# A change to a kernel

A Trainium2 kernel in raw Bass. Each change is traced through the code before it is run; then its result is given, and at the end why.

## The inputs

The reference program's inputs, by name, type and shape:

~~~text
L0_attn_x: float32 [1, 2048, 128]
L0_attn_q_w: float32 [128, 128]
L0_attn_k_w: float32 [128, 128]
L0_attn_v_w: float32 [128, 128]
L0_attn_o_w: float32 [128, 128]
L0_attn_o_b: float32 [128]
L0_attn_unity_scale: float32 []
L0_ffn_W_exp: float32 [128, 512]
L0_ffn_b_exp: float32 [512]
L0_ffn_up_weights: float32 [9, 256, 2, 2]
L0_ffn_up_bias: float32 [512]
L0_ffn_down_weights: float32 [9, 256, 2, 2]
L0_ffn_W_con: float32 [512, 128]
L0_ffn_b_con: float32 [128]
L0_ffn_down_bias: float32 [128]
~~~

## The kernel

This version passes the check below. Parts that the changes do not touch are left out, as marked.

~~~python
from contextlib import ExitStack
import numpy as np
import concourse.bass as bass
from concourse import mybir
F32 = mybir.dt.float32
I32 = mybir.dt.int32
BF16 = mybir.dt.bfloat16
ACT = mybir.ActivationFunctionType
ALU = mybir.AluOpType
AX = mybir.AxisListType
P = 128
S = 2048
NT = S // P
QB = 512
NB = S // QB
TB = QB // P
HID = 512
NC = HID // P
STAGES = 9
NH = 16
D = 8
G = 4
NG = NH // G
STRIDE = 4
LOCAL = 8
KEYS = S // STRIDE
NCH = KEYS // P
PARTS = 3
PROD = PARTS * PARTS * D
ROWS = PROD + PARTS
UPN = NC * (2 ** STAGES // NC * 2 - 2)
DNN = 24 + 2 ** STAGES * 2 - 8
SLOT_LOADS = 2 * PARTS + 3
W = 64
WIN = 3 * (W + 2 * LOCAL) // 4
WSTEP = 3 * W // 4
PADK = 3 * LOCAL // 4
LK = 3 * S // 4 + 32
TK = 3 * P // 4
TWIN = TK + 2 * PADK
BW = (TB - 1) * TK + P
VC = 32
BIG = -1.0e30
EPS = 1e-5
SAFE = 40.0
SC = 2 * QB
NSTEP = 10
def program(nc, x, q_w, k_w, v_w, o_w, o_b, unity, w_exp_t, b_exp, up_near, up_far, up_b, dn_w, w_con, b_con, dn_b,
# ... lines 49 to 52 left out
    with ctx:
        def sb(name, shape, dt=F32):
            return ctx.enter_context(nc.sbuf_tensor(name, shape, dt))
        def sem(name):
            return ctx.enter_context(nc.semaphore(name))
        q_st = nc.dram_tensor("q_parts", [NB, PARTS, P, QB], BF16, kind="Internal").ap()
        ks_st = nc.dram_tensor("k_strided_parts", [NCH, PARTS, P, P], BF16, kind="Internal").ap()
        kl_st = nc.dram_tensor("k_local_parts", [PARTS, P, LK], BF16, kind="Internal").ap()
        m_st = nc.dram_tensor("neg_max_by_query", [PARTS, NB, NH * TB, P], BF16, kind="Internal").ap()
        v_st = nc.dram_tensor("v_local_by_key", [LK, NH * VC], F32, kind="Internal").ap()
        X = sb("resid", [P, NT, P])
        N_MASKS = 2
        XN = sb("xnorm", [P, 2, TB, P])
        XT = sb("xnorm_t", [P, QB])
        GH = sb("gelu_h", [P, NC, QB])
        UPW = sb("up_folded", [P, HID])
        WT = sb("w_exp_t_sb", [P, NC, P])
        WUP = sb("up_near_sb", [P, UPN])
        WUF = sb("up_far_sb", [P, HID])
        WDN = sb("down_stages_sb", [P, DNN])
        DNW = sb("down_folded", [P, NC, P])
        WCON = sb("w_con_sb", [P, NC, P])
        ARENA = sb("probs_all", [P, 10 * SC])
        BEX = sb("b_exp_sb", [P, NC])
        UBC = sb("up_bias_sb", [P, NC])
        BUP = sb("bias_up", [P, NC])
        ONE = sb("ones", [P, P])
        YB = sb("ffn_bias", [P, 2, P])
        OBB = sb("o_bias", [P, P])
        STAT = sb("stats", [P, NT, 6])
        MV = sb("mean_var", [P, NT, 2])
        VE = sb("var_eps", [P, NT])
        RS = sb("rstd", [P, NT])
        ID = sb("ident_sb", [P, P])
        IDB = sb("identb_sb", [P, P], BF16)
        MK = sb("mask_k_sb", [P, P])
        MQ = sb("mask_q_sb", [P, NT, WIN], BF16)
        QW = sb("q_w_sb", [P, P])
        KW = sb("k_w_sb", [P, P])
        VW = sb("v_w_sb", [P, P])
        OW = sb("o_w_sb", [P, P])
        UN = sb("unity_sb", [P, 1])
        SG = sb("sigm", [P, 4])
        QK = [ARENA[:, o:o + 2 * QB] for o in (0, 2 * QB)]
        QKR = ARENA[:, 4 * QB:6 * QB]
        QKP = [ARENA[:, o:o + 3 * QB].bitcast(BF16).rearrange("p (i s) -> p i s", i=PARTS) for o in (6 * QB, 9 * QB)]
        SOF, LOF = QB, QB + P
        VN = sb("v_block", [P, 2, 3, NH, VC])
        VS = sb("v_strided", [P, NCH, NH, VC])
        ZR = sb("zeros", [LK - PADK - 3 * S // 4, NH * VC])
        ZB = sb("zerosb", [P, LK - PADK - 3 * S // 4], BF16)
        XN2 = sb("xnorm2", [P, TB, P])
        XT2 = sb("xnorm2_t", [P, QB])
        XTR = sb("xnorm2_t_by_key", [P, QB])
        RSN = sb("rstd_tmp", [P, NT])
        SQ = sb("squares", [P, 2 * QB], BF16)
        HS = sb("head_sel_sb", [P, 32], BF16)
        NM = sb("norms", [64, NB])
        NX = sb("norms_max", [64, 1])
        FLT = sb("bound_row", [1, 64])
        FLP = sb("bound_products", [1, NH + 1])
        FLAG = sb("bounded", [1, 1], mybir.dt.int32)
        KS = sb("k_strided", [ROWS, NCH, NH, P], BF16)
        QS = sb("q_slots", [ROWS, NG, G, QB], BF16)
        KL = sb("k_local", [ROWS, NG, G, BW], BF16)
        VL = sb("v_local", [P, NG, TB, G, VC])
        PE_ = ARENA[:, 0:8 * SC].rearrange("p (a h c q) -> p a h c q", a=2, h=G, c=2)
        PL = ARENA[:, 8 * SC:10 * SC].rearrange("p (h t q) -> p h t q", h=G, t=TB)
        OS = sb("o_sb", [P, QB])
        RD = sb("rden", [P, TB, G])
        CT = sb("ctx_rows", [P, TB, P])
        CTT = sb("ctx_t", [P, QB])
        MXS = sb("max_strided", [P, NH, TB])
        MXL = sb("max_local", [P, NH, TB])
        MX = sb("neg_max", [P, NH, TB])
        MT = sb("neg_max_t", [NH * TB, P])
        MR = sb("neg_max_rest", [NH * TB, P])
        MP = sb("neg_max_parts", [NH * TB, PARTS, P], BF16)
        PS = ctx.enter_context(nc.psum_tensor("ps", [P, 8, 512], F32))
        ld_x = [sem(f"ld_x{b}") for b in range(2)]
        ld_up = sem("ld_up")
        ld_uf = sem("ld_uf")
        ld_wt = sem("ld_wt")
        ld_dn = sem("ld_dn")
        ld_un = sem("ld_un")
# ... lines 138 to 144 left out
        up_fold = sem("up_fold")
        dn_fold = sem("dn_fold")
        upw_ps = sem("upw_ps")
        upw_sb = sem("upw_sb")
        dnw_ps = sem("dnw_ps")
        dnw_sb = sem("dnw_sb")
        ld_id = sem("ld_id")
        ld_wc = sem("ld_wc")
        bup_ps = sem("bup_ps")
        ln_step = sem("ln_step")
        xn_ready = sem("xn_ready")
        xt_ps = sem("xt_ps")
        xt_ready = sem("xt_ready")
# ... lines 158 to 175 left out
        sig = sem("sig")
# ... lines 177 to 206 left out
        bup_set = sem("bup_set")
        obias_added = sem("obias_added")
        def levels(n, at):
            out, size = [], n
            while size <= NC * HID:
                out.append(ARENA[:, at:at + size])
                at += size
                size *= 2
            return out
        UPB = [WUP[:, 0:2 * NC]] + levels(4 * NC, 0)
        DNB = [WDN[:, 0:2 * NC]] + levels(4 * NC, 2 * NC * HID)
        block = ctx.enter_context(nc.Block())
        @block.sync
        def _(sp):
            sp.dma_start(WUP[:, :], up_near).then_inc(ld_up, 16)
            sp.dma_start(X[:, 0:TB, :], x_t[:, 0:TB, :]).then_inc(ld_x[0], 16)
            sp.dma_start(WDN[:, :], dn_w).then_inc(ld_dn, 16)
            sp.dma_start(X[:, TB:NT, :], x_t[:, TB:NT, :]).then_inc(ld_x[1], 16)
            sp.dma_start(WCON[:, :, :], w_con.rearrange("(c p) d -> p c d", p=P)).then_inc(ld_wc, 16)
            sp.dma_start(QW[:, :], q_w).then_inc(ld_c, 16)
            sp.dma_start(KW[:, :], k_w).then_inc(ld_c, 16)
            sp.dma_start(VW[:, :], v_w).then_inc(ld_c, 16)
# ... lines 229 to 239 left out
            for a, n in ((0, PADK), (PADK + 3 * S // 4, LK - PADK - 3 * S // 4)):
                sp.dma_start(kl_st[:, :, a:a + n].rearrange("j p k -> p j k"),
                             ZB[:, None, 0:n].to_broadcast([P, PARTS, n])).then_inc(pads_out, 16)
                sp.dma_start(v_st[a:a + n, :], ZR[0:n, :]).then_inc(pads_out, 16)
            sp.wait_ge(pads_out, 16 * 6)
            def load_strided(b):
                sp.wait_ge(ks_out[b], 16)
                src = bass.AP(ks_st.tensor, ks_st.offset + b * PARTS * P * P,
                              [[0, PARTS], [NH * P, PARTS * D], [1, NH * P]])
                sp.dma_start(KS[0:PROD, b, :, :].rearrange("r h k -> r (h k)"), src).then_inc(ld_ks[b], 16)
            def load_q(it, g, done):
                for i in range(PARTS):
                    src = bass.AP(q_st.tensor, q_st.offset + (it * PARTS + i) * P * QB + G * g * QB,
                                  [[0, PARTS], [NH * QB, D], [1, G * QB]])
                    rows = slice(i * PARTS * D, (i + 1) * PARTS * D)
                    sp.dma_start(QS[rows, g, :, :].rearrange("r h s -> r (h s)"), src).then_inc(done, 16)
            def load_k(it, g, done):
                keys = kl_st.rearrange("j (d h) s -> (j d) h s", h=NH)[:, G * g:G * (g + 1), it * 3 * P:it * 3 * P + BW]
                for i in range(PARTS):
                    sp.dma_start(KL[i * PARTS * D:(i + 1) * PARTS * D, g, :, :], keys).then_inc(done, 16)
            def load_max(it, g, done):
                sp.dma_start(QS[PROD:ROWS, g, :, :],
                             m_st[:, it, G * g * TB:(G * g + G) * TB, :].rearrange("i (h t) c -> i h (t c)", h=G)
                             ).then_inc(done, 16)
            def load_ones(it, g):
                hs = slice(G * g, G * g + G)
                sp.dma_start(KL[PROD:ROWS, g, :, :], ones_l[:, hs, it * 3 * P:it * 3 * P + BW]).then_inc(ld_q[g], 16)
            def load_v(it, g):
                src = bass.AP(v_st.tensor, v_st.offset + it * 3 * P * NH * VC + G * g * VC,
                              [[NH * VC, TWIN], [TK * NH * VC, TB], [1, G * VC]])
                sp.dma_start(VL[0:TWIN, g, :, :, :].rearrange("p t h c -> p t (h c)"), src).then_inc(ld_q[g], 16)
# ... lines 271 to 341 left out
        def _(pool):
            pool.memset(ZR[:, :], 0.0).then_inc(zero_set, 1)
            pool.memset(ZB[:, :], 0.0).then_inc(zero_set, 1)
            pool.memset(VL[:, :, :, :, :].rearrange("p g w h c -> p (g w h c)"), 0.0).then_inc(vl_zero, 1)
            pool.memset(VN[:, :, :, :, :], 0.0).then_inc(v_zero, 1)
            pool.memset(VS[:, :, :, :], 0.0).then_inc(v_zero, 1)
            pool.wait_ge(v_zero, 2)
            pool.memset(VN[:, :, :, :, D:D + 1], 1.0).then_inc(v_ones, 1)
            pool.memset(VS[:, :, :, D:D + 1], 1.0).then_inc(v_ones, 1)
            for b in range(NB):
                pool.wait_ge(qk_ready, 3 * b + 3)
                if b:
                    pool.wait_ge(nm_ps, b)
                pool.tensor_tensor(SQ[:, :], QK[b % 2], QK[b % 2], ALU.mult).then_inc(sq_done, 1)
        @block.tensor
        def _(pe):
            def transpose_block(b):
                pe.wait_ge(xn_ready, b + 1)
                if b:
                    pe.wait_ge(xt_ready, b)
                for t in range(TB):
                    mm = pe.transpose(PS[:, 0, t * P:(t + 1) * P], XN[:, b % 2, t, :], ID[:, :])
                mm.then_inc(xt_ps, 1)
            def ffn_up(b, chunks=range(NC)):
                pe.wait_ge(xt_ready, b + 1)
                if 2 <= b < NB:
                    pe.wait_ge(qk_ready, 3 * (b - 1))
                    pe.wait_ge(v_ready, 2 * (b - 1))
                for c in chunks:
                    if b % NB:
                        pe.wait_ge(g_ready, NC * (b - 1) + c + 1)
                    pe.matmul(PS[:, 1 + c, :], UPW[:, c * P:(c + 1) * P], XT[:, :], start=True, stop=True).then_inc(h_ps, 1)
            pe.wait_ge(one_set, 1)
            pe.wait_ge(ld_uf, 16 * NC)
            for r in range(NC):
                mm = pe.matmul(PS[:, (6, 7, 4, 5)[r], :], ONE[32 * r:32 * r + 1, :], WUF[32 * r:32 * r + 1, :], start=True, stop=True)
            mm.then_inc(wbc, 1)
            pe.wait_ge(ld_wt, 16)
            for c in range(NC):
                pe.wait_ge(up_fold, STAGES - 2 + c + 1)
                mm = pe.matmul(PS[:, 1, :], WT[:, c, :], UPB[-1][:, c * HID:(c + 1) * HID], start=(c == 0), stop=(c == NC - 1))
            mm.then_inc(upw_ps, 1)
            pe.wait_ge(ld_un, 16 * 3)
            for j in range(NC):
                for c in range(NC):
                    mm = pe.matmul(PS[:, 7, j:j + 1], UPB[-1][:, c * HID + j * P:c * HID + (j + 1) * P], BEX[:, c:c + 1],
                                   start=(c == 0), stop=(c == NC - 1))
            mm.then_inc(bup_ps, 1)
            pe.wait_ge(ld_id, 16)
            transpose_block(0)
            pe.wait_ge(upw_sb, 1)
            ffn_up(0)
            pe.wait_ge(dn_fold, STAGES - 1)
            pe.wait_ge(ld_wc, 16)
            for j in range(NC):
                for c in range(NC):
                    mm = pe.matmul(PS[:, 6, j * P:(j + 1) * P], DNB[-1][:, c * HID + j * P:c * HID + (j + 1) * P], WCON[:, c, :],
                                   start=(c == 0), stop=(c == NC - 1))
            mm.then_inc(dnw_ps, 1)
            def ffn_down(b):
                if b == 0:
                    pe.wait_ge(dnw_sb, 1)
                pe.wait_ge(g_ready, NC * (b + 1))
                if b % NB:
                    pe.wait_ge(y_done, b)
                for t in range(TB):
                    for c in range(NC):
                        mm = pe.matmul(PS[:, 5, t * P:(t + 1) * P], GH[:, c, t * P:(t + 1) * P], DNW[:, c, :],
                                       start=(c == 0), stop=(c == NC - 1))
                mm.then_inc(y_ps, 1)
            def turn_rows(b):
                pe.wait_ge(qx_ready, b + 1)
                if b:
                    pe.wait_ge(qtr_ready, b)
                for t in range(TB):
                    mm = pe.transpose(PS[:, 6, t * P:(t + 1) * P], XN2[:, t, :], ID[:, :])
                mm.then_inc(qt_ps, 1)
            def qkv(b):
                pe.wait_ge(qt_ready, b + 1)
                if b:
                    pe.wait_ge(qk_ready, 3 * b)
                    pe.wait_ge(v_ready, 2 * b)
                pe.matmul(PS[:, 1, :], QW[:, :], XT2[:, :], start=True, stop=True).then_inc(qkv_ps, 1)
                pe.wait_ge(qtr_ready, b + 1)
                pe.matmul(PS[:, 2, :], KW[:, :], XTR[:, :], start=True, stop=True).then_inc(qkv_ps, 1)
                for t in range(TB):
                    mm = pe.matmul(PS[:, 3, t * P:(t + 1) * P], XTR[:, t * P:(t + 1) * P], VW[:, :], start=True, stop=True)
                mm.then_inc(qkv_ps, 1)
            def norm_sums(b):
                pe.wait_ge(sq_done, b + 1)
                if b:
                    pe.wait_ge(nm_step, b)
                for c in range(2):
                    mm = pe.matmul(PS[32 * c:32 * c + 32, 7, :], HS[:, :], SQ[:, QB * c:QB * (c + 1)], start=True, stop=True,
                                   skip_group_check=True)
                mm.then_inc(nm_ps, 1)
# ... lines 438 to 527 left out
            def values_local(it, g):
                n = NG * it + g
                pe.wait_ge(pl_ready, 2 * n + 2)
                for t in range(TB):
                    for h in range(G):
                        mm = pe.matmul(PS[VC * h:VC * (h + 1), 6, t * P:(t + 1) * P], VL[:, g, t, h, :],
                                       PL[:, h, t, :], start=False, stop=True, skip_group_check=True)
                mm.then_inc(o_ps, 1)
            def turn(it, g):
                n = NG * it + g
                pe.wait_ge(o_sb, n + 1)
                if n:
                    pe.wait_ge(o_ctx, n)
                if g == 0 and it:
                    pe.wait_ge(x2_done, it)
                for t in range(TB):
                    mm = pe.transpose(PS[:, 7, t * P:(t + 1) * P], OS[:, t * P:(t + 1) * P], ID[:, :])
                mm.then_inc(ot_ps, 1)
            def ctx_turn(it):
                pe.wait_ge(o_ctx, NG * (it + 1))
                for t in range(TB):
                    mm = pe.transpose(PS[:, 7, t * P:(t + 1) * P], CT[:, t, :], ID[:, :])
                mm.then_inc(ct_ps, 1)
            def project(it):
                pe.wait_ge(ct_sb, it + 1)
                for t in range(TB):
                    mm = pe.matmul(PS[:, 7, t * P:(t + 1) * P], CTT[:, t * P:(t + 1) * P], OW[:, :], start=True, stop=True)
                mm.then_inc(op_ps, 1)
# ... lines 556 to 595 left out
        def _(act):
            for r in range(NC):
                act.dma_start(WUF[32 * r:32 * r + 1, :], up_far[r:r + 1, :]).then_inc(ld_uf, 16)
            act.dma_start(WT[:, :, :], w_exp_t.rearrange("(c p) d -> p c d", p=P)).then_inc(ld_wt, 16)
            act.dma_start(UN[:, :], unity[None, :].partition_broadcast(P).rearrange("p a b -> p (a b)")).then_inc(ld_un, 16)
            act.dma_start(BEX[:, :], b_exp).then_inc(ld_un, 16)
            act.dma_start(UBC[:, :], up_b).then_inc(ld_un, 16)
            act.dma_start(ID[:, :], ident).then_inc(ld_id, 16)
            act.wait_ge(ld_un, 16 * 3)
            act.activation(SG[:, 0:1], UN[:, :], ACT.Exp, scale=-1.0).then_inc(sig, 1)
            def operand(b):
                act.wait_ge(xt_ps, b + 1)
                if b:
                    act.wait_ge(h_ps, NC * b)
                act.activation(XT[:, :], PS[:, 0, :], ACT.Copy).then_inc(xt_ready, 1)
            def gelu(b):
                for c in range(NC):
                    act.wait_ge(h_ps, NC * b + c + 1)
                    if b and c == 0:
                        act.wait_ge(y_ps, b)
                    if b == 0 and c == 0:
                        act.wait_ge(bup_set, 1)
                    act.activation(GH[:, c, :], PS[:, 1 + c, :], ACT.Gelu, bias=BUP[:, c:c + 1]).then_inc(g_ready, 1)
            def qkv(b):
                q, sk, lk = QK[b % 2][:, 0:QB], QK[b % 2][:, SOF:LOF], QK[b % 2][:, LOF:2 * QB]
                act.wait_ge(qt_ps, b + 1)
                if b:
                    act.wait_ge(qkv_ps, 3 * b)
                act.activation(XT2[:, :], PS[:, 6, :], ACT.Copy).then_inc(qt_ready, 1)
                xs = PS[:, 6, :].rearrange("p (a r) -> p a r", r=STRIDE)
                act.activation(XTR[:, 0:P], xs[:, :, 0], ACT.Copy).then_inc(qtr_part, 1)
                act.activation(XTR[:, P:QB].rearrange("p (a r) -> p a r", r=STRIDE - 1), xs[:, :, 1:STRIDE],
                               ACT.Copy).then_inc(qtr_ready, 1)
                act.wait_ge(qkv_ps, 3 * b + 1)
                if b >= 2:
                    act.wait_ge(split, 4 * (b - 1))
                    act.wait_ge(sq_done, b - 1)
                act.activation(q, PS[:, 1, :], ACT.Copy, scale=SG[:, 2:3]).then_inc(qk_ready, 1)
                act.wait_ge(qkv_ps, 3 * b + 2)
                act.activation(sk, PS[:, 2, 0:P], ACT.Copy).then_inc(qk_ready, 1)
                act.activation(lk, PS[:, 2, P:QB], ACT.Copy).then_inc(qk_ready, 1)
                act.wait_ge(qkv_ps, 3 * b + 3)
                if b >= 2:
                    act.wait_ge(v_out[b - 2], 16)
                act.activation(VN[:, b % 2, :, :, 0:D], PS[:, 3, P:QB].rearrange("p (t h d) -> p t h d", t=3, d=D),
                               ACT.Copy).then_inc(v_ready, 1)
                act.activation(VS[:, b, :, 0:D], PS[:, 3, 0:P].rearrange("p (h d) -> p h d", d=D),
                               ACT.Copy).then_inc(v_ready, 1)
                act.wait_ge(v_ready, 2 * b + 1)
                act.dma_start(v_st[PADK + 3 * P * b:PADK + 3 * P * (b + 1), :].rearrange("(t p) c -> p t c", p=P),
                              VN[:, b % 2].rearrange("p t h c -> p t (h c)")).then_inc(v_out[b], 16)
            act.wait_ge(sig, 3)
            act.activation(SG[:, 3:4], SG[:, 0:1], ACT.Gelu).then_inc(sig, 1)
            act.wait_ge(upw_ps, 1)
            act.activation(UPW[:, :], PS[:, 1, :], ACT.Copy).then_inc(upw_sb, 1)
            operand(0)
            for b in range(NB + 1):
                if b < NB:
                    gelu(b)
                if b == 0:
                    act.wait_ge(dnw_ps, 1)
                    act.activation(DNW[:, :, :].rearrange("p c d -> p (c d)"), PS[:, 6, :], ACT.Copy).then_inc(dnw_sb, 1)
                if b < NB - 1:
                    operand(b + 1)
                if b == 1:
                    act.wait_ge(v_ones, 2)
                if b >= 1:
                    qkv(b - 1)
            act.wait_ge(sig, 4)
            act.activation(SG[:, 3:4], SG[:, 0:1], ACT.Exp).then_inc(sig, 1)
            for b in range(NB):
                act.wait_ge(ks_out[b], 16)
            for b in range(NB):
# ... lines 669 to 671 left out
            for it in range(NB):
                for g in range(NG):
                    u = NG * it + g
                    for s in range(NSTEP):
# ... lines 676 to 678 left out
                        if s < 8:
                            pair, h = s // G, s % G
                            if u and h == 0:
                                act.wait_ge(pv_half, 2 * (u - 1) + pair + 1)
                            act.activation(PE_[:, pair, h, :, :], PS[:, b0:b0 + 2, :], ACT.Exp).then_inc(p_ready, 1)
                        else:
                            if u:
                                act.wait_ge(o_ps, u)
                            h = 2 * (s - 8)
                            act.activation(PL[:, h:h + 2, :, :].rearrange("p h t q -> p h (t q)"),
                                           PS[:, b0:b0 + 2, :], ACT.Exp).then_inc(p_ready, 1)
            act.wait_ge(sig, 5)
            act.activation(SG[:, 3:4], SG[:, 0:1], ACT.Gelu).then_inc(sig, 1)
            operand(NB)
            for b in range(NB, 2 * NB):
                gelu(b)
# ... lines 695 to 697 left out
        def _(dve):
            lnc = [0]
            def ln_link(ins):
                lnc[0] += 1
                ins.then_inc(ln_step, 1)
            def ln_next(ins):
                ln_link(ins)
                dve.wait_ge(ln_step, lnc[0])
            def moments(a, n):
                for t in range(a, a + n):
                    ln_link(dve.bn_stats(STAT[:, t, :], X[:, t, :]))
                dve.wait_ge(ln_step, lnc[0])
                for t in range(a, a + n):
                    ln_link(dve.bn_aggr(MV[:, t, :], STAT[:, t, :]))
                dve.wait_ge(ln_step, lnc[0])
            def rstd(a, n):
                v, y, z = VE[:, a:a + n], RS[:, a:a + n], RSN[:, a:a + n]
                ln_next(dve.tensor_scalar(v, MV[:, a:a + n, 1], EPS, None, ALU.add))
                ln_next(dve.tensor_scalar(z.bitcast(I32), v.bitcast(I32), 1, None, ALU.logical_shift_right))
                ln_next(dve.tensor_scalar(y.bitcast(I32), z.bitcast(I32), -1.0, float(0x5F3759DF), ALU.mult, ALU.add))
                for _ in range(3):
                    ln_next(dve.scalar_tensor_tensor(z, y, -0.5, y, ALU.mult, ALU.mult))
                    ln_next(dve.tensor_tensor(z, z, v, ALU.mult))
                    ln_next(dve.scalar_tensor_tensor(y, z, 1.5, y, ALU.add, ALU.mult))
            def layernorm(a, n):
                moments(a, n)
                rstd(a, n)
            def normalize(b, xn, done):
                if done is xn_ready:
                    xn = xn[:, b % 2]
                for t in range(TB):
                    i = (b % NB) * TB + t
                    ins = dve.tensor_scalar(xn[:, t, :], X[:, i, :], MV[:, i, 0:1], RS[:, i:i + 1], ALU.subtract, ALU.mult)
                ins.then_inc(done, 1)
            def add_bias(b):
                ts = slice((b % NB) * TB, (b % NB) * TB + TB)
                dve.wait_ge(xn_ready, b + 1)
                bias = YB[:, 0:1, :].to_broadcast([P, TB, P])
                dve.scalar_tensor_tensor(X[:, ts, :], bias, 0.5, X[:, ts, :], ALU.mult, ALU.add).then_inc(r_ready, 1)
            dve.memset(ONE[:, :], 1.0).then_inc(one_set, 1)
            dve.wait_ge(ld_un, 16 * 3)
            dve.wait_ge(sig, 1)
            dve.tensor_scalar(SG[:, 1:2], SG[:, 0:1], float(np.sqrt(D)), float(np.sqrt(D)), ALU.mult, ALU.add).then_inc(sig, 1)
            dve.wait_ge(sig, 2)
            dve.reciprocal(SG[:, 2:3], SG[:, 1:2]).then_inc(sig, 1)
            def widen(new, old, w, m, done):
                v = new.rearrange("p (m h s) -> p m h s", m=m, h=2)
                o = old.rearrange("p (m s) -> p m s", m=m)[:, :, None, :].to_broadcast(list(v.shape))
                dve.tensor_tensor(v, o, w, ALU.mult).then_inc(done, 1)
            dve.wait_ge(ld_up, 16)
            at = 2 * NC
            for st in range(1, STAGES - 2):
                n = NC * 2 ** (st + 1)
                w = WUP[:, at:at + n].rearrange("p (m h s) -> p m h s", m=NC, h=2)
                widen(UPB[st], UPB[st - 1], w, NC, up_fold)
                dve.wait_ge(up_fold, st)
                at += n
            dve.wait_ge(wbc, 1)
            widen(UPB[STAGES - 2], UPB[STAGES - 3], PS[:, 6:8, :].rearrange("p a (m h s) -> p (a m) h s", m=2, h=2), NC, up_fold)
            dve.wait_ge(up_fold, STAGES - 2)
            for c in range(NC):
                widen(UPB[STAGES - 1][:, c * HID:(c + 1) * HID], UPB[STAGES - 2][:, c * HID // 2:(c + 1) * HID // 2],
                      PS[:, 4 + c // 2, :].rearrange("p (m h s) -> p m h s", m=1, h=2), 1, up_fold)
            dve.wait_ge(ld_x[0], 16)
            layernorm(0, TB)
            normalize(0, XN, xn_ready)
            def lengthen(st, w, at, n):
                new, old = DNB[st], DNB[st - 1]
                m = n // 2
                o = old.rearrange("p (c m) -> p c m", c=NC)[:, :, :, None].to_broadcast([P, NC, m, 2])
                dve.tensor_tensor(new.rearrange("p (c m h) -> p c m h", c=NC, h=2), o, w, ALU.mult).then_inc(dn_fold, 1)
                dve.wait_ge(dn_fold, st)
            dve.wait_ge(ld_dn, 16)
            lengthen(1, WDN[:, 2 * NC:6 * NC].rearrange("p (c m h) -> p c m h", c=NC, h=2), 2 * NC, 4)
            at = 6 * NC
            for st in range(2, STAGES):
                n = 2 ** (st + 1)
                w = WDN[:, at:at + n].rearrange("p (m h) -> p m h", h=2)[:, None, :, :].to_broadcast([P, NC, n // 2, 2])
                lengthen(st, w, at, n)
                at += n
            dve.wait_ge(bup_ps, 1)
            dve.tensor_tensor(BUP[:, :], PS[:, 7, 0:NC], UBC[:, :], ALU.add).then_inc(bup_set, 1)
            dve.wait_ge(ld_x[1], 16)
            layernorm(TB, NT - TB)
            normalize(1, XN, xn_ready)
            dve.wait_ge(ld_c, 16 * 11)
            dve.tensor_tensor(YB[:, 0, :], YB[:, 0, :], YB[:, 1, :], ALU.add).then_inc(r_ready, 1)
            dve.wait_ge(r_ready, 1)
            def ffn_ahead(b):
                dve.wait_ge(xt_ps, b)
                normalize(b + 1, XN, xn_ready)
            def ffn_sum(b):
                add_bias(b)
                dve.wait_ge(r_ready, b + 2)
                dve.wait_ge(y_ps, b + 1)
                ts = slice((b % NB) * TB, (b % NB) * TB + TB)
                dve.scalar_tensor_tensor(X[:, ts, :], PS[:, 5, :].rearrange("p (t d) -> p t d", t=TB), 0.5, X[:, ts, :],
                                         ALU.mult, ALU.add).then_inc(y_done, 1)
            def split_block(b):
                dve.wait_ge(qk_ready, 3 * b + 3)
# ... lines 798 to 809 left out
            def norms(b):
                dve.wait_ge(nm_ps, b + 1)
                dve.tensor_reduce(NM[:, b:b + 1], PS[0:64, 7, :], AX.X, ALU.max).then_inc(nm_step, 1)
            for b in range(NB):
                ffn_sum(b)
# ... lines 815 to 828 left out
            dve.wait_ge(nm_step, NB)
            dve.tensor_reduce(NX[:, :], NM[:, :], AX.X, ALU.max).then_inc(nm_step, 1)
            dve.wait_ge(bt_ps, 1)
            dve.tensor_copy(FLT[:, :], PS[0:1, 7, 0:64]).then_inc(nm_step, 1)
            dve.wait_ge(nm_step, NB + 2)
            dve.tensor_tensor(FLP[:, 0:NH], FLT[:, 0:NH], FLT[:, 32:32 + NH], ALU.mult).then_inc(nm_step, 1)
            dve.wait_ge(nm_step, NB + 3)
            dve.tensor_reduce(FLP[:, NH:NH + 1], FLP[:, 0:NH], AX.X, ALU.max).then_inc(nm_step, 1)
# ... lines 837 to 885 left out
            def finish_block(it):
                ts = slice(it * TB, it * TB + TB)
                dve.tensor_tensor(X[:, ts, :], X[:, ts, :], OBB[:, None, :].to_broadcast([P, TB, P]), ALU.add).then_inc(obias_added, 1)
                dve.wait_ge(ct_ps, it + 1)
                dve.tensor_copy(CTT[:, :], PS[:, 7, :]).then_inc(ct_sb, 1)
                dve.wait_ge(obias_added, it + 1)
                dve.wait_ge(op_ps, it + 1)
                dve.tensor_tensor(X[:, ts, :], PS[:, 7, :].rearrange("p (t d) -> p t d", t=TB), X[:, ts, :],
                                  ALU.add).then_inc(x2_done, 1)
            def mask_local(it, g):
                n = NG * it + g
                for c in range(2):
                    dve.wait_ge(p_ready, NSTEP * n + 9 + c)
                    pl = PL[:, 2 * c:2 * c + 2, :, :].rearrange("p h t q -> p (h t) q")
                    dve.scalar_tensor_tensor(pl, pl, 3.0e38, MK[:, None, :].to_broadcast([P, 2 * TB, P]), ALU.min,
                                             ALU.mult).then_inc(pl_ready, 1)
# ... lines 902 to 927 left out
def constants():
# ... lines 929 to 932 left out
    far = np.abs(rel[:, None] - q[None, :]) > LOCAL
# ... lines 934 to 945 left out
    return {
        "ident": np.eye(P, dtype=np.float32), "identb": np.eye(P).astype(bf),
        "mask_k": mask_k.astype(np.float32), "mask_q": mq.astype(bf), "head_sel": np.tile(np.eye(NH, 32), (D, 1)).astype(bf),
        "ones_s": np.ones((PARTS, NCH, NH, P)).astype(bf), "ones_l": ones_l.astype(bf),
        "zeros_q": np.zeros((PARTS, NB, NH * TB, P)).astype(bf),
    }
def up_layout(w):
    w = w.reshape(STAGES, HID // 2, 2, 2)
    p, c, h = (np.arange(n).reshape(sh) for n, sh in ((P, (P, 1, 1, 1)), (NC, (1, NC, 1, 1)), (2, (1, 1, 2, 1))))
    near = []
    for st in range(STAGES - 2):
        s = np.arange(2 ** st)
        pair = (c * 2 ** (6 - st) + (p >> (st + 1))) * 2 ** st + s
        near.append(w[st][pair, h, (p >> st) & 1].reshape(P, -1))
    c, s = np.arange(NC)[:, None, None], np.arange(P)
    seven = w[STAGES - 2][(c >> 1) * P + s, h[0], c & 1]
    eight = w[STAGES - 1].transpose(2, 1, 0)
    return np.concatenate(near, 1), np.concatenate([seven.reshape(2, HID), eight.reshape(2, HID)])
def down_layout(w):
    w = w.reshape(STAGES, HID // 2, 2, 2)
    p, c, h = np.arange(P)[:, None, None], np.arange(NC)[:, None], np.arange(2)
    out = [w[STAGES - 1][(c & 1) * P + p, c >> 1, h].reshape(P, -1)]
    c4, h8 = np.arange(NC)[:, None, None], np.arange(2)[:, None]
    out.append(w[STAGES - 2][h8 * P + p[..., None], c4 & 1, h].reshape(P, -1))
    for st in range(STAGES - 3, -1, -1):
        hi = np.arange(2 ** (8 - st))[:, None]
        out.append(w[st][hi * 2 ** st + (p & (2 ** st - 1)), (p >> st) & 1, h].reshape(P, -1))
    return np.concatenate(out, 1)
_INS = ["L0_attn_x", "L0_attn_q_w", "L0_attn_k_w", "L0_attn_v_w", "L0_attn_o_w", "L0_attn_o_b", "L0_attn_unity_scale",
        "L0_ffn_W_exp", "L0_ffn_b_exp", "L0_ffn_up_weights", "L0_ffn_up_far", "L0_ffn_up_bias", "L0_ffn_down_weights", "L0_ffn_W_con",
        "L0_ffn_b_con", "L0_ffn_down_bias"]
def kernel(**inputs):
# ... lines 978 to 993 left out
    for name, a in arrays.items():
        args.append(nc.dram_tensor(name, a.shape, mybir.dt.from_np(a.dtype), kind="ExternalInput").ap())
    args.append(nc.dram_tensor("out", (1, S, P), F32, kind="ExternalOutput").ap())
# ... lines 997 to 1000 left out
~~~

## The check

Each version is built for the chip and then run in the instruction-level simulator with its race detector on. The run must end, and the outputs must be finite and agree with the reference within bounds. A version can fail by a data race, a semaphore race, a deadlock, NaN or inf, wrong values, a read of memory that it has not written, or a refusal by the build. The simulator fills memory that was never written with NaN and refuses most reads of bytes that still belong to an earlier tile.

## Change 1, to the kernel above

~~~diff
--- before.py
+++ after.py
@@ -29,7 +29,8 @@
 PROD = PARTS * PARTS * D
 ROWS = PROD + PARTS
 UPN = NC * (2 ** STAGES // NC * 2 - 2)
-DNN = 24 + 2 ** STAGES * 2 - 8
+MIX = 2 * NC
+NEAR = 2 * MIX + UPN
 SLOT_LOADS = 2 * PARTS + 3
 W = 64
 WIN = 3 * (W + 2 * LOCAL) // 4
@@ -67,21 +68,24 @@
         GH = sb("gelu_h", [P, NC, QB])
         UPW = sb("up_folded", [P, HID])
         WT = sb("w_exp_t_sb", [P, NC, P])
-        WUP = sb("up_near_sb", [P, UPN])
+        WUP = sb("up_near_sb", [P, NEAR])
         WUF = sb("up_far_sb", [P, HID])
-        WDN = sb("down_stages_sb", [P, DNN])
+        WDN = sb("down_near_sb", [P, NEAR])
         DNW = sb("down_folded", [P, NC, P])
         WCON = sb("w_con_sb", [P, NC, P])
         ARENA = sb("probs_all", [P, 10 * SC])
         BEX = sb("b_exp_sb", [P, NC])
         UBC = sb("up_bias_sb", [P, NC])
         BUP = sb("bias_up", [P, NC])
+        KUP = sb("up_mix", [P, NC, NC])
+        KDN = sb("down_mix", [P, NC, NC])
+        KU = sb("up_mixed", [P, NC, NC])
+        XB = sb("minus_mean_rstd", [P, TB])
         ONE = sb("ones", [P, P])
         YB = sb("ffn_bias", [P, 2, P])
         OBB = sb("o_bias", [P, P])
         STAT = sb("stats", [P, NT, 6])
         MV = sb("mean_var", [P, NT, 2])
-        VE = sb("var_eps", [P, NT])
         RS = sb("rstd", [P, NT])
         ID = sb("ident_sb", [P, P])
         IDB = sb("identb_sb", [P, P], BF16)
@@ -104,7 +108,6 @@
         XN2 = sb("xnorm2", [P, TB, P])
         XT2 = sb("xnorm2_t", [P, QB])
         XTR = sb("xnorm2_t_by_key", [P, QB])
-        RSN = sb("rstd_tmp", [P, NT])
         SQ = sb("squares", [P, 2 * QB], BF16)
         HS = sb("head_sel_sb", [P, 32], BF16)
         NM = sb("norms", [64, NB])
@@ -151,6 +154,15 @@
         ld_id = sem("ld_id")
         ld_wc = sem("ld_wc")
         bup_ps = sem("bup_ps")
+        bup_step = sem("bup_step")
+        ld_bx = sem("ld_bx")
+        up_mix = sem("up_mix")
+        dn_mix = sem("dn_mix")
+        wc_mix = sem("wc_mix")
+        mv_ready = sem("mv_ready")
+        rs_ready = sem("rs_ready")
+        xb_ready = sem("xb_ready")
+        table = sem("table")
         ln_step = sem("ln_step")
         xn_ready = sem("xn_ready")
         xt_ps = sem("xt_ps")
@@ -213,16 +225,17 @@
                 at += size
                 size *= 2
             return out
-        UPB = [WUP[:, 0:2 * NC]] + levels(4 * NC, 0)
-        DNB = [WDN[:, 0:2 * NC]] + levels(4 * NC, 2 * NC * HID)
+        UPB = [WUP[:, 2 * MIX:2 * MIX + 2 * NC]] + levels(4 * NC, 0)
+        WCM = ARENA[:, 2 * NC * HID:3 * NC * HID].rearrange("p (o j d) -> p o j d", o=NC, j=NC)
+        DNB = [WDN[:, 2 * MIX:2 * MIX + 2 * NC]] + levels(4 * NC, 3 * NC * HID)[:STAGES - 3]
         block = ctx.enter_context(nc.Block())
         @block.sync
         def _(sp):
-            sp.dma_start(WUP[:, :], up_near).then_inc(ld_up, 16)
             sp.dma_start(X[:, 0:TB, :], x_t[:, 0:TB, :]).then_inc(ld_x[0], 16)
             sp.dma_start(WDN[:, :], dn_w).then_inc(ld_dn, 16)
+            sp.dma_start(WUP[:, :], up_near).then_inc(ld_up, 16)
+            sp.dma_start(WCON[:, :, :], w_con.rearrange("(c p) d -> p c d", p=P)).then_inc(ld_wc, 16)
             sp.dma_start(X[:, TB:NT, :], x_t[:, TB:NT, :]).then_inc(ld_x[1], 16)
-            sp.dma_start(WCON[:, :, :], w_con.rearrange("(c p) d -> p c d", p=P)).then_inc(ld_wc, 16)
             sp.dma_start(QW[:, :], q_w).then_inc(ld_c, 16)
             sp.dma_start(KW[:, :], k_w).then_inc(ld_c, 16)
             sp.dma_start(VW[:, :], v_w).then_inc(ld_c, 16)
@@ -348,11 +361,23 @@
             pool.wait_ge(v_zero, 2)
             pool.memset(VN[:, :, :, :, D:D + 1], 1.0).then_inc(v_ones, 1)
             pool.memset(VS[:, :, :, D:D + 1], 1.0).then_inc(v_ones, 1)
-            for b in range(NB):
+            def rstd(first, n, seen):
+                pool.wait_ge(mv_ready, seen)
+                pool.tensor_scalar(RS[:, first:first + n], MV[:, first:first + n, 1], EPS, -0.5, ALU.add, ALU.pow).then_inc(rs_ready, 1)
+            def squares(b):
                 pool.wait_ge(qk_ready, 3 * b + 3)
                 if b:
                     pool.wait_ge(nm_ps, b)
                 pool.tensor_tensor(SQ[:, :], QK[b % 2], QK[b % 2], ALU.mult).then_inc(sq_done, 1)
+            rstd(0, TB, TB)
+            rstd(TB, NT - TB, NT)
+            for b in range(NB):
+                rstd(b * TB, TB, NT + (b + 1) * TB)
+                if b:
+                    squares(b - 1)
+            squares(NB - 1)
+            for b in range(NB):
+                rstd(b * TB, TB, 2 * NT + (b + 1) * TB)
         @block.tensor
         def _(pe):
             def transpose_block(b):
@@ -376,28 +401,28 @@
             for r in range(NC):
                 mm = pe.matmul(PS[:, (6, 7, 4, 5)[r], :], ONE[32 * r:32 * r + 1, :], WUF[32 * r:32 * r + 1, :], start=True, stop=True)
             mm.then_inc(wbc, 1)
+            pe.wait_ge(ld_id, 16)
+            transpose_block(0)
+            pe.wait_ge(dn_fold, STAGES - 3)
+            for j in range(NC):
+                pe.wait_ge(wc_mix, j + 1)
+                for o in range(NC):
+                    mm = pe.matmul(PS[:, 2, j * P:(j + 1) * P], DNB[-1][:, j * P:(j + 1) * P], WCM[:, o, j, :],
+                                   start=(o == 0), stop=(o == NC - 1))
+            mm.then_inc(dnw_ps, 1)
+            pe.wait_ge(ld_bx, 16 * 2)
+            pe.wait_ge(up_fold, STAGES - 3)
+            for j in range(NC):
+                mm = pe.matmul(PS[:, 3, j:j + 1], UPB[STAGES - 3][:, j * P:(j + 1) * P], BEX[:, j:j + 1], start=True, stop=True)
+            mm.then_inc(bup_ps, 1)
             pe.wait_ge(ld_wt, 16)
             for c in range(NC):
                 pe.wait_ge(up_fold, STAGES - 2 + c + 1)
                 mm = pe.matmul(PS[:, 1, :], WT[:, c, :], UPB[-1][:, c * HID:(c + 1) * HID], start=(c == 0), stop=(c == NC - 1))
             mm.then_inc(upw_ps, 1)
-            pe.wait_ge(ld_un, 16 * 3)
-            for j in range(NC):
-                for c in range(NC):
-                    mm = pe.matmul(PS[:, 7, j:j + 1], UPB[-1][:, c * HID + j * P:c * HID + (j + 1) * P], BEX[:, c:c + 1],
-                                   start=(c == 0), stop=(c == NC - 1))
-            mm.then_inc(bup_ps, 1)
-            pe.wait_ge(ld_id, 16)
-            transpose_block(0)
             pe.wait_ge(upw_sb, 1)
+            pe.wait_ge(bup_set, 1)
             ffn_up(0)
-            pe.wait_ge(dn_fold, STAGES - 1)
-            pe.wait_ge(ld_wc, 16)
-            for j in range(NC):
-                for c in range(NC):
-                    mm = pe.matmul(PS[:, 6, j * P:(j + 1) * P], DNB[-1][:, c * HID + j * P:c * HID + (j + 1) * P], WCON[:, c, :],
-                                   start=(c == 0), stop=(c == NC - 1))
-            mm.then_inc(dnw_ps, 1)
             def ffn_down(b):
                 if b == 0:
                     pe.wait_ge(dnw_sb, 1)
@@ -596,13 +621,11 @@
         def _(act):
             for r in range(NC):
                 act.dma_start(WUF[32 * r:32 * r + 1, :], up_far[r:r + 1, :]).then_inc(ld_uf, 16)
+            act.dma_start(ID[:, :], ident).then_inc(ld_id, 16)
+            act.dma_start(BEX[:, :], b_exp).then_inc(ld_bx, 16)
+            act.dma_start(UBC[:, :], up_b).then_inc(ld_bx, 16)
             act.dma_start(WT[:, :, :], w_exp_t.rearrange("(c p) d -> p c d", p=P)).then_inc(ld_wt, 16)
             act.dma_start(UN[:, :], unity[None, :].partition_broadcast(P).rearrange("p a b -> p (a b)")).then_inc(ld_un, 16)
-            act.dma_start(BEX[:, :], b_exp).then_inc(ld_un, 16)
-            act.dma_start(UBC[:, :], up_b).then_inc(ld_un, 16)
-            act.dma_start(ID[:, :], ident).then_inc(ld_id, 16)
-            act.wait_ge(ld_un, 16 * 3)
-            act.activation(SG[:, 0:1], UN[:, :], ACT.Exp, scale=-1.0).then_inc(sig, 1)
             def operand(b):
                 act.wait_ge(xt_ps, b + 1)
                 if b:
@@ -630,6 +653,8 @@
                 if b >= 2:
                     act.wait_ge(split, 4 * (b - 1))
                     act.wait_ge(sq_done, b - 1)
+                if b == 0:
+                    act.wait_ge(sig, 3)
                 act.activation(q, PS[:, 1, :], ACT.Copy, scale=SG[:, 2:3]).then_inc(qk_ready, 1)
                 act.wait_ge(qkv_ps, 3 * b + 2)
                 act.activation(sk, PS[:, 2, 0:P], ACT.Copy).then_inc(qk_ready, 1)
@@ -644,25 +669,36 @@
                 act.wait_ge(v_ready, 2 * b + 1)
                 act.dma_start(v_st[PADK + 3 * P * b:PADK + 3 * P * (b + 1), :].rearrange("(t p) c -> p t c", p=P),
                               VN[:, b % 2].rearrange("p t h c -> p t (h c)")).then_inc(v_out[b], 16)
-            act.wait_ge(sig, 3)
-            act.activation(SG[:, 3:4], SG[:, 0:1], ACT.Gelu).then_inc(sig, 1)
+            act.wait_ge(xb_ready, 1)
+            for t in range(TB):
+                ins = act.activation(XN[:, 0, t, :], X[:, t, :], ACT.Identity, bias=XB[:, t:t + 1], scale=RS[:, t:t + 1])
+            ins.then_inc(xn_ready, 1)
+            act.wait_ge(dn_mix, 1)
+            act.wait_ge(ld_wc, 16)
+            for j in range(NC):
+                for o in range(NC):
+                    ins = act.activation(WCM[:, o, j, :], WCON[:, o, :], ACT.Copy, scale=KDN[:, o, j:j + 1])
+                ins.then_inc(wc_mix, 1)
+            act.wait_ge(ld_un, 16)
+            act.activation(SG[:, 0:1], UN[:, :], ACT.Exp, scale=-1.0).then_inc(sig, 1)
+            act.wait_ge(sig, 1)
+            act.activation(SG[:, 3:4], SG[:, 0:1], ACT.Gelu).then_inc(table, 1)
+            act.wait_ge(dnw_ps, 1)
+            act.activation(DNW[:, :, :].rearrange("p c d -> p (c d)"), PS[:, 2, :], ACT.Copy).then_inc(dnw_sb, 1)
+            operand(0)
             act.wait_ge(upw_ps, 1)
             act.activation(UPW[:, :], PS[:, 1, :], ACT.Copy).then_inc(upw_sb, 1)
-            operand(0)
             for b in range(NB + 1):
                 if b < NB:
                     gelu(b)
-                if b == 0:
-                    act.wait_ge(dnw_ps, 1)
-                    act.activation(DNW[:, :, :].rearrange("p c d -> p (c d)"), PS[:, 6, :], ACT.Copy).then_inc(dnw_sb, 1)
                 if b < NB - 1:
                     operand(b + 1)
                 if b == 1:
                     act.wait_ge(v_ones, 2)
                 if b >= 1:
                     qkv(b - 1)
-            act.wait_ge(sig, 4)
-            act.activation(SG[:, 3:4], SG[:, 0:1], ACT.Exp).then_inc(sig, 1)
+            act.wait_ge(table, 1)
+            act.activation(SG[:, 3:4], SG[:, 0:1], ACT.Exp).then_inc(table, 1)
             for b in range(NB):
                 act.wait_ge(ks_out[b], 16)
             for b in range(NB):
@@ -687,8 +723,8 @@
                             h = 2 * (s - 8)
                             act.activation(PL[:, h:h + 2, :, :].rearrange("p h t q -> p h (t q)"),
                                            PS[:, b0:b0 + 2, :], ACT.Exp).then_inc(p_ready, 1)
-            act.wait_ge(sig, 5)
-            act.activation(SG[:, 3:4], SG[:, 0:1], ACT.Gelu).then_inc(sig, 1)
+            act.wait_ge(table, 2)
+            act.activation(SG[:, 3:4], SG[:, 0:1], ACT.Gelu).then_inc(table, 1)
             operand(NB)
             for b in range(NB, 2 * NB):
                 gelu(b)
@@ -708,17 +744,11 @@
                     ln_link(dve.bn_stats(STAT[:, t, :], X[:, t, :]))
                 dve.wait_ge(ln_step, lnc[0])
                 for t in range(a, a + n):
-                    ln_link(dve.bn_aggr(MV[:, t, :], STAT[:, t, :]))
-                dve.wait_ge(ln_step, lnc[0])
+                    dve.bn_aggr(MV[:, t, :], STAT[:, t, :]).then_inc(mv_ready, 1)
+            rsc = [0]
             def rstd(a, n):
-                v, y, z = VE[:, a:a + n], RS[:, a:a + n], RSN[:, a:a + n]
-                ln_next(dve.tensor_scalar(v, MV[:, a:a + n, 1], EPS, None, ALU.add))
-                ln_next(dve.tensor_scalar(z.bitcast(I32), v.bitcast(I32), 1, None, ALU.logical_shift_right))
-                ln_next(dve.tensor_scalar(y.bitcast(I32), z.bitcast(I32), -1.0, float(0x5F3759DF), ALU.mult, ALU.add))
-                for _ in range(3):
-                    ln_next(dve.scalar_tensor_tensor(z, y, -0.5, y, ALU.mult, ALU.mult))
-                    ln_next(dve.tensor_tensor(z, z, v, ALU.mult))
-                    ln_next(dve.scalar_tensor_tensor(y, z, 1.5, y, ALU.add, ALU.mult))
+                rsc[0] += 1
+                dve.wait_ge(rs_ready, rsc[0])
             def layernorm(a, n):
                 moments(a, n)
                 rstd(a, n)
@@ -735,17 +765,31 @@
                 bias = YB[:, 0:1, :].to_broadcast([P, TB, P])
                 dve.scalar_tensor_tensor(X[:, ts, :], bias, 0.5, X[:, ts, :], ALU.mult, ALU.add).then_inc(r_ready, 1)
             dve.memset(ONE[:, :], 1.0).then_inc(one_set, 1)
-            dve.wait_ge(ld_un, 16 * 3)
-            dve.wait_ge(sig, 1)
-            dve.tensor_scalar(SG[:, 1:2], SG[:, 0:1], float(np.sqrt(D)), float(np.sqrt(D)), ALU.mult, ALU.add).then_inc(sig, 1)
-            dve.wait_ge(sig, 2)
-            dve.reciprocal(SG[:, 2:3], SG[:, 1:2]).then_inc(sig, 1)
             def widen(new, old, w, m, done):
                 v = new.rearrange("p (m h s) -> p m h s", m=m, h=2)
                 o = old.rearrange("p (m s) -> p m s", m=m)[:, :, None, :].to_broadcast(list(v.shape))
                 dve.tensor_tensor(v, o, w, ALU.mult).then_inc(done, 1)
+            def mix(out, w, done):
+                dve.tensor_tensor(out.rearrange("p (h l) (i k) -> p h (l i) k", h=2, i=2),
+                                  w[:, 0:MIX].rearrange("p (h m) -> p h m", h=2)[:, :, :, None].to_broadcast([P, 2, NC, 2]),
+                                  w[:, MIX:2 * MIX].rearrange("p (m k) -> p m k", k=2)[:, None, :, :].to_broadcast([P, 2, NC, 2]),
+                                  ALU.mult).then_inc(done, 1)
+            dve.wait_ge(ld_x[0], 16)
+            layernorm(0, TB)
+            dve.scalar_tensor_tensor(XB[:, :], MV[:, 0:TB, 0], -1.0, RS[:, 0:TB], ALU.mult, ALU.mult).then_inc(xb_ready, 1)
+            dve.wait_ge(ld_dn, 16)
+            mix(KDN, WDN, dn_mix)
+            at = 2 * MIX + 2 * NC
+            for st in range(1, STAGES - 2):
+                n = NC * 2 ** (st + 1)
+                o = DNB[st - 1][:, :, None].to_broadcast([P, n // 2, 2])
+                w = WDN[:, at:at + n].rearrange("p (m h) -> p m h", h=2)
+                dve.tensor_tensor(DNB[st].rearrange("p (m h) -> p m h", h=2), o, w, ALU.mult).then_inc(dn_fold, 1)
+                dve.wait_ge(dn_fold, st)
+                at += n
             dve.wait_ge(ld_up, 16)
-            at = 2 * NC
+            mix(KUP, WUP, up_mix)
+            at = 2 * MIX + 2 * NC
             for st in range(1, STAGES - 2):
                 n = NC * 2 ** (st + 1)
                 w = WUP[:, at:at + n].rearrange("p (m h s) -> p m h s", m=NC, h=2)
@@ -758,28 +802,22 @@
             for c in range(NC):
                 widen(UPB[STAGES - 1][:, c * HID:(c + 1) * HID], UPB[STAGES - 2][:, c * HID // 2:(c + 1) * HID // 2],
                       PS[:, 4 + c // 2, :].rearrange("p (m h s) -> p m h s", m=1, h=2), 1, up_fold)
-            dve.wait_ge(ld_x[0], 16)
-            layernorm(0, TB)
-            normalize(0, XN, xn_ready)
-            def lengthen(st, w, at, n):
-                new, old = DNB[st], DNB[st - 1]
-                m = n // 2
-                o = old.rearrange("p (c m) -> p c m", c=NC)[:, :, :, None].to_broadcast([P, NC, m, 2])
-                dve.tensor_tensor(new.rearrange("p (c m h) -> p c m h", c=NC, h=2), o, w, ALU.mult).then_inc(dn_fold, 1)
-                dve.wait_ge(dn_fold, st)
-            dve.wait_ge(ld_dn, 16)
-            lengthen(1, WDN[:, 2 * NC:6 * NC].rearrange("p (c m h) -> p c m h", c=NC, h=2), 2 * NC, 4)
-            at = 6 * NC
-            for st in range(2, STAGES):
-                n = 2 ** (st + 1)
-                w = WDN[:, at:at + n].rearrange("p (m h) -> p m h", h=2)[:, None, :, :].to_broadcast([P, NC, n // 2, 2])
-                lengthen(st, w, at, n)
-                at += n
+            dve.wait_ge(up_mix, 1)
             dve.wait_ge(bup_ps, 1)
-            dve.tensor_tensor(BUP[:, :], PS[:, 7, 0:NC], UBC[:, :], ALU.add).then_inc(bup_set, 1)
+            dve.tensor_tensor(KU[:, :, :], KUP[:, :, :], PS[:, 3, 0:NC][:, None, :].to_broadcast([P, NC, NC]), ALU.mult).then_inc(bup_step, 1)
+            dve.wait_ge(bup_step, 1)
+            dve.tensor_reduce(BUP[:, :], KU[:, :, :], AX.X, ALU.add).then_inc(bup_step, 1)
+            dve.wait_ge(bup_step, 2)
+            dve.wait_ge(ld_bx, 16 * 2)
+            dve.tensor_tensor(BUP[:, :], BUP[:, :], UBC[:, :], ALU.add).then_inc(bup_set, 1)
             dve.wait_ge(ld_x[1], 16)
             layernorm(TB, NT - TB)
+            dve.wait_ge(xn_ready, 1)
             normalize(1, XN, xn_ready)
+            dve.wait_ge(sig, 1)
+            dve.tensor_scalar(SG[:, 1:2], SG[:, 0:1], float(np.sqrt(D)), float(np.sqrt(D)), ALU.mult, ALU.add).then_inc(sig, 1)
+            dve.wait_ge(sig, 2)
+            dve.reciprocal(SG[:, 2:3], SG[:, 1:2]).then_inc(sig, 1)
             dve.wait_ge(ld_c, 16 * 11)
             dve.tensor_tensor(YB[:, 0, :], YB[:, 0, :], YB[:, 1, :], ALU.add).then_inc(r_ready, 1)
             dve.wait_ge(r_ready, 1)
@@ -949,10 +987,16 @@
         "ones_s": np.ones((PARTS, NCH, NH, P)).astype(bf), "ones_l": ones_l.astype(bf),
         "zeros_q": np.zeros((PARTS, NB, NH * TB, P)).astype(bf),
     }
+def mix_layout(w):
+    p, h = np.arange(P), np.arange(2)
+    far = w[STAGES - 1][h[None, :, None] * P + p[:, None, None]]
+    near = w[STAGES - 2][h[None, :, None] * P + p[:, None, None]]
+    far, near = far[:, :, 0], near[:, :, 0]
+    return np.concatenate([far.transpose(0, 2, 1, 3).reshape(P, -1), near.transpose(0, 2, 1, 3).reshape(P, -1)], 1)
 def up_layout(w):
     w = w.reshape(STAGES, HID // 2, 2, 2)
     p, c, h = (np.arange(n).reshape(sh) for n, sh in ((P, (P, 1, 1, 1)), (NC, (1, NC, 1, 1)), (2, (1, 1, 2, 1))))
-    near = []
+    near = [mix_layout(w)]
     for st in range(STAGES - 2):
         s = np.arange(2 ** st)
         pair = (c * 2 ** (6 - st) + (p >> (st + 1))) * 2 ** st + s
@@ -963,14 +1007,12 @@
     return np.concatenate(near, 1), np.concatenate([seven.reshape(2, HID), eight.reshape(2, HID)])
 def down_layout(w):
     w = w.reshape(STAGES, HID // 2, 2, 2)
-    p, c, h = np.arange(P)[:, None, None], np.arange(NC)[:, None], np.arange(2)
-    out = [w[STAGES - 1][(c & 1) * P + p, c >> 1, h].reshape(P, -1)]
-    c4, h8 = np.arange(NC)[:, None, None], np.arange(2)[:, None]
-    out.append(w[STAGES - 2][h8 * P + p[..., None], c4 & 1, h].reshape(P, -1))
+    p, h = np.arange(P)[:, None, None], np.arange(2)
+    near = [mix_layout(w)]
     for st in range(STAGES - 3, -1, -1):
-        hi = np.arange(2 ** (8 - st))[:, None]
-        out.append(w[st][hi * 2 ** st + (p & (2 ** st - 1)), (p >> st) & 1, h].reshape(P, -1))
-    return np.concatenate(out, 1)
+        hi = np.arange(NC * 2 ** (6 - st))[:, None]
+        near.append(w[st][hi * 2 ** st + (p & (2 ** st - 1)), (p >> st) & 1, h].reshape(P, -1))
+    return np.concatenate(near, 1)
 _INS = ["L0_attn_x", "L0_attn_q_w", "L0_attn_k_w", "L0_attn_v_w", "L0_attn_o_w", "L0_attn_o_b", "L0_attn_unity_scale",
         "L0_ffn_W_exp", "L0_ffn_b_exp", "L0_ffn_up_weights", "L0_ffn_up_far", "L0_ffn_up_bias", "L0_ffn_down_weights", "L0_ffn_W_con",
         "L0_ffn_b_con", "L0_ffn_down_bias"]
~~~

### Trace

1. The diff in order.
 - `DNN` becomes `MIX = 8` and `NEAR = 16 + 1016 = 1032`. WUP and WDN become [P, 1032].
 - KUP, KDN, KU and XB are new; VE and RSN go.
 - Nine semaphores are new.
 - UPB[0] moves to columns 16:24. WCM takes ARENA 4096:6144. DNB starts at 6144 and is cut to seven entries.
 - The sync and ACT DMAs are reordered. ld_un drops to one DMA, and ld_bx has two.
 - Pool computes rstd with `ALU.pow`, and squares move one block later.
 - PE folds down into bank 2 and the bias into bank 3, both before the up fold in bank 1.
 - ACT normalizes block 0, scales WCON into WCM, and uses `table`.
 - DVE loses the Newton steps and gains mix, the short down fold and the three-step bias.
 - The host layouts gain `mix_layout`.

2. Arena extents. `levels(16, 0)` gives sizes 16, 32, ..., 2048, a sum of 4080, so it ends below 4096. WCM has 4·4·128 = 2048 columns and ends at 6144. `levels(16, 6144)` would end at 10224 of 10240; the first six are kept, 16 to 512. `DNB[-1]` is DNB[6], 512 columns, so `j * P:(j + 1) * P` fits. No overlap among the three.

3. Later tenants. QK occupies 0:2048 and QKP[1] occupies 4608:6144, over WCM. ACT's `qkv(0)` writes QK after `act.wait_ge(upw_ps, 1)`, and the upw matmuls follow the bias and down matmuls on PE. The Trainium skill's TensorE page states that matmuls start and complete in program order. DVE's `split_block` waits `qk_ready`, behind the same chain. The old reads are finished.

4. Host layout against the down fold. First entry, st = 6: `hi` has 4 values and the index shape is (P,4,2), giving 8 columns, as DNB[0] needs. Last, st = 0: 256·2 = 512. The sum is 1016, plus 16 is 1032. DVE at st = 1: n = 16, `at` = 24, [P,8,2]; st = 3: n = 64; st = 6: n = 512, ending at 24 + 1008 = 1032. Column order is chunk, then input bits 6 down to 0, matching the natural index.

5. Is the mix matrix right? `far` is transposed to [p, out, half, in], flat a·4 + half·2 + b. `mix` sets out[h,l,i,k] = far[h,(l,i)]·near[(l,i),k]. Stage 8 has output bit h, pair half l (bit 7 already transformed) and input bit i. Stage 7 has output bit l, pair half i (old bit 8) and input k. So K[p, 2h+l, 2i+k] is the product of stages 8 and 7. The output view has offsets 8h + 4l + 2i + k; (l i) merges at step 2, so [P,2,4,2] is one pattern.

6. Does the new sum equal the old one? The down matrix is K[p,o,j] times the within-chunk product N_j[p,m]. Contracting with WCON over (o,p) is Σ_o DNB[:, j].T @ (KDN[:,o,j]·WCON[:,o,:]), as written. For the bias, PS[:,3,j] is chunk j through stages 0 to 6; KU multiplies by K over j and the reduce on X sums j. Both agree.

7. Block 0 normalization. DVE bn_aggr raises mv_ready to 4; Pool `rstd(0, TB, TB)` waits 4, writes RS[:,0:4] and raises rs_ready to 1; DVE waits 1. That wait also covers its own MV writes. XB = -mean·rstd; ACT waits xb_ready and computes rstd·x - mean·rstd. X is covered through DVE's `ld_x[0]` wait. Could DVE alter X during ACT's read? `add_bias(0)` has `dve.wait_ge(xn_ready, b + 1)`, which needs ACT's last of four. ACT is strict FIFO per the skill's tensor page, so the first three are done.

8. Two engines now raise xn_ready. ACT raises it to 1; DVE has `dve.wait_ge(xn_ready, 1)` before `normalize(1, ...)`. The increments are ordered.

9. rstd counts. Waits are 4, 16, then 20, 24, 28, 32, then 36 to 48. mv_ready grows by one per tile: 4, 16, and four per later block if the unseen calls are four tiles each. rs_ready ends at 10 against `rsc`. Each DVE `rstd` waits before a next statistics round can overwrite MV or STAT, so no wait is met early. The operand MV[:, a:a+n, 1] is SBUF, legal for Pool; the Trainium skill does not say whether Pool lacks pow.

10. Does Pool's interleaving stall? It does rstd(b+1) after squares(b-1), which needs qk_ready 3b. DVE reaches layernorm(b+1) after y_ps b+2, which needs gelu(b+1), and ACT issues qkv(b-1) before it. squares(b-1) also needs nm_ps b-1, from PE `norm_sums(b-2)`, whose place is left out, as are DVE lines 815 to 828. If DVE waited for norms(b-1) before moments(b), a cycle would form; the printed lines do not show that. This stays open.

11. Start-up order on PE. wbc needs only one_set and ld_uf. The transpose needs ACT's xn_ready. The down fold needs dn_fold 6 (loop st 1..6) and wc_mix 1..4. The bias needs up_fold 6 and ld_bx 32. The upw fold needs up_fold 8..11: one from stage 7, four from stage 8. DVE waits wbc, already raised, and bup_ps, raised before upw. ACT waits dnw_ps, xt_ps, upw_ps in PE order. No cycle.

12. PSUM. Banks 4 to 7 hold wbc while DVE reads them; PE meanwhile writes banks 0, 2, 3 and 1. ffn_up(0) writes 1 to 4. Bank 1 follows upw_sb. Bank 2 was read by the DNW copy, earlier in ACT's FIFO than upw_sb. Bank 3 was read by KU before bup_set, which PE now waits. Bank 4 was last read before up_fold 11. The four one-column groups in bank 3 are complete in one matmul each, and each j in bank 2 closes before the next start, so cleared bits harm no sum.

13. Scalars and tables. ld_un 16 has one DMA. sig goes 1 (ACT), 2, 3 (DVE), and `qkv(0)` waits 3 before reading SG[:,2:3]. That needs DVE past normalize(1), itself independent of qkv. table goes 1, 2, 3 with matching waits. BUP is written by the reduce, then read after bup_step 2. UBC is covered by ld_bx 32; KUP by up_mix.

14. The forecast is a pass. The riskiest new access is the ffn_up(0) write to bank 3 against DVE's read for KU, closed by `pe.wait_ge(bup_set, 1)`. The remaining doubt is a stall through Pool's new order with the omitted DVE and PE lines, then Pool's pow.

Verdict before the run: it passes the check (chance of passing: 82 in 100).

### Result

The version was refused by the build.

~~~text
AssertionError: tensor_scalar on nc.gpsimd: op0=add and op1=pow must each be one of bypass, add, subtract, mult, max, min, is_equal, is_gt, is_ge, is_le, is_lt, the Pool engine's TENSOR_SCALAR op set (neuron-cc: NCC_IXCG966 "Instruction engine check failed (Pool)"; a bit-vector op pair is a Vector-engine-only form there, NCC_IBIR766). not_equal and the bit-vector ops run on nc.vector.tensor_scalar; divide, pow, mod and abs_max on neither engine's tensor_scalar
  line 1039, in kernel: program(nc, *args)
  line 354, in program: @block.gpsimd
  line 372, in _: rstd(0, TB, TB)
  line 366, in rstd: pool.tensor_scalar(RS[:, first:first + n], MV[:, first:first + n, 1], EPS, -0.5, ALU.add, ALU.pow).then_inc(rs_ready, 1)
~~~

## Trying a fix

Step 9 of the trace left this open: whether Pool has pow. The message, which is whole, settles it: `op1=pow` is outside Pool's `tensor_scalar` set, raised first from `rstd(0, TB, TB)`. All of the change's Pool `rstd` calls share that line, and the message denies pow to Vector's form too. The cure is to bring back the Newton sequence on DVE, where its shift is legal.

~~~diff
--- before.py
+++ after.py
@@ -87,4 +87,6 @@
         STAT = sb("stats", [P, NT, 6])
         MV = sb("mean_var", [P, NT, 2])
+        VE = sb("var_eps", [P, NT])
+        RSN = sb("rstd_tmp", [P, NT])
         RS = sb("rstd", [P, NT])
         ID = sb("ident_sb", [P, P])
@@ -160,6 +162,4 @@
         dn_mix = sem("dn_mix")
         wc_mix = sem("wc_mix")
-        mv_ready = sem("mv_ready")
-        rs_ready = sem("rs_ready")
         xb_ready = sem("xb_ready")
         table = sem("table")
@@ -362,21 +362,9 @@
             pool.memset(VN[:, :, :, :, D:D + 1], 1.0).then_inc(v_ones, 1)
             pool.memset(VS[:, :, :, D:D + 1], 1.0).then_inc(v_ones, 1)
-            def rstd(first, n, seen):
-                pool.wait_ge(mv_ready, seen)
-                pool.tensor_scalar(RS[:, first:first + n], MV[:, first:first + n, 1], EPS, -0.5, ALU.add, ALU.pow).then_inc(rs_ready, 1)
-            def squares(b):
+            for b in range(NB):
                 pool.wait_ge(qk_ready, 3 * b + 3)
                 if b:
                     pool.wait_ge(nm_ps, b)
                 pool.tensor_tensor(SQ[:, :], QK[b % 2], QK[b % 2], ALU.mult).then_inc(sq_done, 1)
-            rstd(0, TB, TB)
-            rstd(TB, NT - TB, NT)
-            for b in range(NB):
-                rstd(b * TB, TB, NT + (b + 1) * TB)
-                if b:
-                    squares(b - 1)
-            squares(NB - 1)
-            for b in range(NB):
-                rstd(b * TB, TB, 2 * NT + (b + 1) * TB)
         @block.tensor
         def _(pe):
@@ -745,9 +733,15 @@
                 dve.wait_ge(ln_step, lnc[0])
                 for t in range(a, a + n):
-                    dve.bn_aggr(MV[:, t, :], STAT[:, t, :]).then_inc(mv_ready, 1)
-            rsc = [0]
+                    ln_link(dve.bn_aggr(MV[:, t, :], STAT[:, t, :]))
+                dve.wait_ge(ln_step, lnc[0])
             def rstd(a, n):
-                rsc[0] += 1
-                dve.wait_ge(rs_ready, rsc[0])
+                v, y, z = VE[:, a:a + n], RS[:, a:a + n], RSN[:, a:a + n]
+                ln_next(dve.tensor_scalar(v, MV[:, a:a + n, 1], EPS, None, ALU.add))
+                ln_next(dve.tensor_scalar(z.bitcast(I32), v.bitcast(I32), 1, None, ALU.logical_shift_right))
+                ln_next(dve.tensor_scalar(y.bitcast(I32), z.bitcast(I32), -1.0, float(0x5F3759DF), ALU.mult, ALU.add))
+                for _ in range(3):
+                    ln_next(dve.scalar_tensor_tensor(z, y, -0.5, y, ALU.mult, ALU.mult))
+                    ln_next(dve.tensor_tensor(z, z, v, ALU.mult))
+                    ln_next(dve.scalar_tensor_tensor(y, z, 1.5, y, ALU.add, ALU.mult))
             def layernorm(a, n):
                 moments(a, n)
~~~

The sequence uses only forms that the passing kernel built, and each link waits on `ln_step`, so MV and RS have landed before `XB` reads them. ACT still gets them through `xb_ready`. VE and RSN return 128 bytes per partition; the printed tensors total about 180 KiB. Pool regains its old order, which removes the doubt of step 10. The mixes, short folds and bias remain unproved, since the build stopped before the DVE block. Chance of passing: 83 in 100.

The patched version passed the check.

The pass confirms that the refusal is cured, and that the mixes, short folds and three-step bias of change 1 build and agree with the reference beside it; the patched version was not run on a chip. The patch gives up a part of the change: the root no longer runs on Pool, beside DVE. Pool's restored order was not tested alone, so whether the new one would have stalled stays unknown. No other printed line uses `ALU.pow`.

## Why change 1 failed

The rule is that of the build: an engine's `tensor_scalar` takes only the ops in that engine's set. It comes from the message, which names the two ops and no operand. Before the change these lines kept it, since DVE made its first guess with a shift, a multiply and an add, and then refined it in three Newton rounds of `ALU.mult` and `ALU.add`. No semaphore order or numeric value plays a part.

On a chip. The build refuses this version, so no program exists and nothing reaches a chip.

The trace in hindsight. Step 9 went wrong by leaving the deciding question open. It settled that the operand "is SBUF, legal for Pool", but left the op itself unsettled, and step 14 then put Pool's pow last among the doubts. The printed code held a sign: the passing kernel spends a shift, an integer guess and three Newton rounds on exactly this value, and `ALU.pow` occurs in none of its printed lines. The op list stands only in the message, so the code made the suspicion strong without proving it. An op that is new to the kernel deserved first place among the risks, ahead of the stall of step 10.

Step 5 gave the right arithmetic for the output view in `mix`, `(l i)` at step 2. The patched version keeps that view and passes, so the builder accepts it and its values agree.

Step 11 has a false detail: it says that ACT waits `dnw_ps`, `xt_ps`, `upw_ps` "in PE order", but PE raises `xt_ps` in `transpose_block(0)` before `dnw_ps`. Its conclusion stands, since PE needs nothing from ACT's `operand(0)` before it raises `dnw_ps` and `upw_ps`.

To carry over. When a change gives an instruction an ALU op that the kernel does not already use in that instruction on that engine, check the op against that engine's form of the instruction, even where another engine's lines use it; here `pow` is refused in `tensor_scalar` on Pool, and by the message Vector's form does not take it either.
